# A change to a kernel

A Trainium2 kernel in raw Bass. Each change is traced through the code before it is run; then its result is given, and at the end why.

## The inputs

From the reference program:

~~~python
kernel_name = 'mk_seq_postln_d1_jaxref_r4_fa05a4'
~~~

The reference program's inputs, by name, type and shape:

~~~text
L0_attn_x: float32 [8, 1024, 256]
L0_attn_Wq: float32 [256, 256]
L0_attn_bq: float32 [256]
L0_attn_Wk: float32 [256, 256]
L0_attn_bk: float32 [256]
L0_attn_Wv: float32 [256, 256]
L0_attn_bv: float32 [256]
L0_attn_Wo: float32 [256, 256]
L0_attn_bo: float32 [256]
L0_ffn_router_w0: float32 [256, 32]
L0_ffn_wg0: float32 [32, 256, 128]
L0_ffn_wu0: float32 [32, 256, 128]
L0_ffn_wd0: float32 [32, 128, 256]
L0_ffn_router_w1: float32 [256, 32]
L0_ffn_wg1: float32 [32, 256, 128]
L0_ffn_wu1: float32 [32, 256, 128]
L0_ffn_wd1: float32 [32, 128, 256]
~~~

## The kernel

This version passes the check below. Parts that the changes do not touch are left out, as marked.

~~~python
import numpy as np
import concourse.bass as bass
from concourse import mybir
from contextlib import ExitStack
F32, BF16, I32, U32 = mybir.dt.float32, mybir.dt.bfloat16, mybir.dt.int32, mybir.dt.uint32
F32R = mybir.dt.float32r
ALU, ACT, AX = mybir.AluOpType, mybir.ActivationFunctionType, mybir.AxisListType
P = 128
L, D, H, DH = 1024, 256, 16, 16
DC = D // P
G = 4
HALF = 512
KC = L // P
UPB = H // G
STEPS = (L // HALF) * KC
SPB = UPB * STEPS
# ... lines 17 to 30 left out
NE, HID, NG, TOPK = 32, 128, 2, 2
RSQRT_SEED = 0x5F3759DF
def n_tiles(tokens):
    return (tokens * TOPK + NE * (P - 1)) // P
def const_layout(tiles):
    at, out = 0, {}
# ... lines 37 to 41 left out
def schedule(nb):
    b_jobs, a_jobs = {}, {}
    put = lambda jobs, t, k, *job: jobs.setdefault((t, k), []).append(job)
    for b in range(nb):
        start, end = SPB * b, SPB * (b + 1)
        for u in range(UPB):
            put(b_jobs, start + STEPS * u - 5, 0, "M", UPB * b + u)
        for c, at in enumerate((start - 46, start - 20)):
            for q in range(QUARTERS):
                put(b_jobs, at + q, 1, "Q", b, c, q)
# ... lines 52 to 69 stand in the diff
        for kk in range(TOPK):
            pool.indirect_dma_start(dram["list"], bass.IndirectOffsetOnAxis(ap=keep["listed"][:, kk, t:t + 1], axis=0),
                                    keep["token"][:, b * KC + t:b * KC + t + 1], None).then_inc(keep["s_list"], 16)
def attention_phase(nc, nb, dram, keep, cols):
# ... lines 74 to 80 stand in the diff
    for t in range(first, steps_end):
        for k in range(2):
            if 0 <= t < n_steps:
                for j in HEADS[2 * k:2 * k + 2]:
                    b_no[("S", t, j)] = nb_all
                    nb_all += 1
            for job in b_jobs.get((t, k), []):
                b_no[job] = nb_all
                nb_all += 1
            if 0 <= t + LEAD < n_steps:
                a_no[("A", t + LEAD, k)] = na_all
                na_all += 2
            for job in a_jobs.get((t, k), []):
                a_no[job] = na_all
                na_all += 1
    with ExitStack() as ctx:
        sb = lambda name, shape, dt=F32: ctx.enter_context(nc.sbuf_tensor(name + "_sb", shape, dt))
        ps = lambda name, shape: ctx.enter_context(nc.psum_tensor(name, shape, F32))
        sem = lambda name: ctx.enter_context(nc.semaphore(name))
        x_t = sb("x_t", [P, DC, L])
        w_q, w_k, w_v, w_o = (sb(n, [P, DC, D]) for n in ("w_q", "w_k", "w_v", "w_o"))
        bias = sb("bias", [P, 3, DC])
        bo_row = sb("bo_row", [P, D])
        trig = sb("trig", [P, 2, L])
        router = sb("router", [P, DC, NG * NE])
        feat_qk = sb("feat_qk", [P, 2, L])
        feat = [feat_qk[:, i, :] for i in range(2)]
        x1_t = feat_qk[:, :, :].rearrange("p n l -> p (n l)").rearrange("p (t c q) -> p t c q", c=DC, q=P)
        swapped = sb("swapped", [P, L])
        parts = [sb(f"parts_{n}", [P, NPART, L]) for n in "qk"]
        q_stack = [sb(f"q_stack{i}", [P, PAIRS_U, L]) for i in range(NSTK)]
        k_stack = [sb(f"k_stack{i}", [P, PAIRS_U, L]) for i in range(NSTK)]
# ... lines 113 to 115 left out
        row_max = sb("row_max", [P, 2, PAIRS_U * KC])
        max_parts = sb("max_parts", [P, 2, NPART, PAIRS_U * KC])
        max_rows = sb("max_rows", [G * KC * NPART, P])
        o_raw = sb("o_raw", [P, 2, HALF])
        o_feat = [sb(f"o_feat{i}", [P, DC, L]) for i in range(2)]
        o_den = sb("o_den", [P, DC, L])
        listed = keep["listed"]
# ... lines 123 to 129 stand in the diff
        shifted = sb("shifted", [P, KC * NG * NE + KC * NG])
        exps = shifted
        denom = sb("denom", [P, KC * NG])
        hot = [sb(f"hot{i}", [P, NG, KC, NE], BF16) for i in range(TOPK)]
        totals, incl = (sb(n, [P, NG * NE * KC]) for n in ("totals", "incl"))
        rank_of = logits[:, :, :].rearrange("p a e -> p (a e)")
        tri_bf, ones_bf = (sb(n, [P, P], BF16) for n in ("tri_bf", "ones_bf"))
# ... lines 137 to 139 left out
        s_par, s_xt, s_y = sem("parameters_in"), sem("x_t_in"), sem("y_in")
        s_set, s_ones = sem("constants_made"), sem("ones_made")
        s_bfill, s_bdrain = sem("b_filled"), sem("b_drained")
        s_afill, s_adrain = sem("a_filled"), sem("a_drained")
        s_pv, s_ocp = sem("pv_done"), sem("o_copied")
        s_den = sem("den_moved")
        s_oraw = sem("o_raw_out")
        s_swap, s_parts = sem("swapped_in"), sem("parts_out")
        s_pool, s_mask = sem("pool_step"), sem("upper_parts_made")
# ... lines 149 to 154 stand in the diff
        s_blank, s_cleared = sem("blank_out"), sem("list_cleared")
        s_list = keep["s_list"]
        block = ctx.enter_context(nc.Block())
        consts = keep["consts"]
        con = lambda name: consts[:, cols[name][0]:cols[name][0] + cols[name][1]]
        pool_no = {}
        k_step = lambda b, c: SPB * b + (-40, -14)[c]
        pool_order = []
        for b in range(nb):
            for c in range(DC):
# ... lines 165 to 177 stand in the diff
            at = pool_no[("split", (b, c))] + 3 * which
            n = b * DC + c
            f = feat[which]
            eng.wait_ge(s_bdrain, b_no[("QK"[which], b, c, QUARTERS - 1)] + 1)
            eng.wait_ge(s_swap, 16 * 2 * (2 * n + which + 1))
            eng.tensor_tensor(f[:, :], f[:, :], trig[:, 0, :], ALU.mult).then_inc(s_pool, 1)
            eng.tensor_tensor(swapped[:, :], swapped[:, :], trig[:, 1, :], ALU.mult).then_inc(s_pool, 1)
            eng.wait_ge(s_pool, at + 2)
            eng.tensor_tensor(f[:, :], f[:, :], swapped[:, :], ALU.add).then_inc(s_pool, 1)
        def lower(eng, b, c, which):
# ... lines 188 to 191 left out
            eng.tensor_tensor(parts[which][:, 1, :], feat[which][:, :], parts[which][:, 0, :],
                              ALU.subtract).then_inc(s_pool, 1)
        def upper(vec, b, c, which):
            n = b * DC + c
            vec.wait_ge(s_pool, pool_no[("split", (b, c))] + 3 * (which + 1))
# ... lines 197 to 199 left out
                              ALU.bitwise_and).then_inc(s_mask, 1)
        def norm_o(eng, b):
            at = pool_no[("norm_o", (b,))]
            eng.wait_ge(s_oraw, 16 * (G + 1) * UPB * (b + 1))
            eng.wait_ge(s_den, 16 * (2 + H) * (b + 1))
            for c in range(DC):
                o = o_feat[b % 2][:, c, :]
# ... lines 207 to 212 stand in the diff
            for dst, src in ((w_q, "w_q"), (bias, "bias"), (w_k, "w_k"), (consts, "consts"), (trig, "trig"), (w_v, "w_v"),
                             (w_o, "w_o"), (bo_row, "bo_row"), (router, "router")):
                sp.dma_start(dst[:], dram[src][:]).then_inc(s_par, 16)
            def swap(b, c, which):
                sp.wait_ge(s_bdrain, b_no[("QK"[which], b, c, QUARTERS - 1)] + 1)
                if which == 1:
                    sp.wait_ge(s_pool, pool_no[("split", (b, c))] + 3)
                elif (b, c) != (0, 0):
# ... lines 221 to 223 left out
            def parts_out(b, c, which):
                sp.wait_ge(s_pool, pool_no[("split", (b, c))] + 7 + which)
# ... lines 226 to 228 left out
            def stack(u):
# ... lines 230 to 232 left out
                if u >= NSTK:
                    sp.wait_ge(s_bfill, b_no[("S", STEPS * (u - NSTK + 1) - 1, HEADS[-1])] + 1)
# ... lines 235 to 253 left out
            def o_out(u):
                b, g = divmod(u, UPB)
                sp.wait_ge(s_ocp, 2 * (u + 1))
                if g == 0 and b >= 2:
                    sp.wait_ge(s_afill, a_no[("O", b - 2, KC - 1)] + 1)
# ... lines 259 to 270 left out
            def den_out(b):
# ... lines 272 to 276 left out
                for h in range(H):
                    lo = h % (P // DH) * DH
                    sp.dma_start(o_den[lo:lo + DH, h * DH // P, :],
                                 dram["inv"][b, h:h + 1, :].to_broadcast([DH, L])).then_inc(s_den, 16)
            def blank(i):
                tiles = dram["rows"].rearrange("(t p) w -> p t w", p=P)[:, i * BLANK:min((i + 1) * BLANK, n_tiles(nb * L)), :]
                if i == 0:
                    sp.wait_ge(s_ones, 2 * NSTK + 4)
                    sp.dma_start(dram["list"].rearrange("(p a w) o -> p a (w o)", p=P, w=D),
                                 keep["blank"][:, 0:D].bitcast(I32).unsqueeze(1).to_broadcast([P, NE * nb * L // (P * D), D])
                                 ).then_inc(s_cleared, 16)
                sp.dma_start(tiles, keep["blank"][:, :].unsqueeze(1).to_broadcast([P, tiles.shape[1], D + 2])
                             ).then_inc(s_blank, 16)
            def next_x(b):
                sp.wait_ge(s_bfill, max(b_no[("K", b - 1, 1, QUARTERS - 1)], b_no[("V", b - 1, KC - 1)]) + 1)
                sp.dma_start(x_t[:, :, :], dram["x_t"][b]).then_inc(s_xt, 16)
            def residual(b):
                if b:
                    sp.wait_ge(s_x1, 16 * b)
# ... lines 296 to 302 stand in the diff
            for i in range(n_blank):
                turns.append(((i + 1) * (n_steps - 8) / (n_blank + 1) + 0.5, 9, blank, (i,)))
            for b in range(nb):
                for c in range(DC):
                    t = k_step(b, c)
                    turns.append((t + 1, 0, swap, (b, c, 0)))
                    turns.append((t + 3, 0, swap, (b, c, 1)))
                    turns.append((t + 9, 0, parts_out, (b, c, 0)))
                    turns.append((t + 10, 0, parts_out, (b, c, 1)))
                    for g in (2 * c, 2 * c + 1):
                        u = UPB * b + g
                        turns.append((max(t + 11, STEPS * (u - 2) + 1), 1, stack, (u,)))
                turns.append((SPB * b + 43, 4, residual, (b,)))
                turns.append((SPB * (b + 1) + 4, 4, den_in, (b,)))
                turns.append((SPB * (b + 1) + 7, 4, den_out, (b,)))
                turns.append((SPB * (b + 1) + 36, 5, x1_out, (b,)))
                if b + 1 < nb:
                    turns.append((SPB * b + 3, 6, next_x, (b + 1,)))
            for u in range(n_units):
                turns.append((STEPS * u - 4, 2, max_row, (u,)))
                turns.append((STEPS * (u + 1) + 2, 3, o_out, (u,)))
            turns.sort(key=lambda x: (x[0], x[1]))
            for _, _, transfer, args in turns:
                transfer(*args)
            sp.wait_ge(s_x1, 16 * nb)
# ... lines 328 to 330 left out
        def _(pool):
# ... lines 332 to 341 left out
            pool.memset(keep["blank"][:, :], 0.0).then_inc(s_ones, 1)
            pool.wait_ge(s_ones, 2 * NSTK + 4)
            pool.wait_ge(s_par, 16 * 9)
            for _, name, args in pool_order:
                if name == "split" and args == (0, 0):
                    pool.wait_ge(s_pool, SPLIT_STEPS)
                elif name == "split":
                    rotate(pool, *args, 0)
                    rotate(pool, *args, 1)
                    lower(pool, *args, 0)
                    lower(pool, *args, 1)
                elif name == "bias_y":
                    b, = args
                    pool.wait_ge(s_y, 16 * (b + 1))
                    pool.tensor_tensor(y[:, :, :], y[:, :, :], bo_row[:, :].unsqueeze(1).to_broadcast([P, KC, D]),
# ... lines 357 to 362 stand in the diff
                    pool.wait_ge(s_cleared, 16)
                    list_tokens(pool, b, dram, keep)
        @block.scalar
        def _(act):
            filled = [0]
            def arrived():
# ... lines 369 to 371 left out
            def features(which, b, c, q):
# ... lines 373 to 375 left out
                elif q == 0:
                    act.wait_ge(s_pool, split_done(b * DC + c - 1))
                    if c == 1 and b >= 2:
                        act.wait_ge(s_afill, a_no[("L", b - 2)] + 1)
                act.activation(feat[which][:, q * QUARTER:(q + 1) * QUARTER], src[:, 0:QUARTER], ACT.Identity,
                               bias=bias[:, which, c:c + 1]).then_inc(s_bdrain, 1)
            def values(b, i):
                src = arrived()
                if b >= 2:
                    act.wait_ge(s_pv, SPB * (b - 1))
                act.activation(v_sb[b % 2][:, i * H * VW:(i + 1) * H * VW].rearrange("p (h d) -> p h d", d=VW)[:, :, 0:DH],
                               src[:, 0:D].rearrange("p (h d) -> p h d", d=DH), ACT.Copy).then_inc(s_bdrain, 1)
            def columns(b, i):
                src = arrived()
                act.wait_ge(s_pool, split_done(min((b + 2) * DC, nb * DC - 1)))
                if i == 0 and b == nb - 1:
                    act.wait_ge(s_afill, a_no[("L", b - 1)] + 1)
# ... lines 393 to 399 left out
            for t in range(first, steps_end):
                n = t - PV_LAG
                for k in range(2):
                    if 0 <= t < n_steps:
                        for j in HEADS[2 * k:2 * k + 2]:
# ... lines 405 to 407 left out
                            act.activation(probs[t % NPR][:, j, :], src[:, :], ACT.Exp,
                                           scale=float(DH) ** -0.5).then_inc(s_bdrain, 1)
                    for name, *args in b_jobs.get((t, k), []):
                        if name in ("Q", "K"):
                            features("QK".index(name), *args)
                        elif name == "V":
                            values(*args)
                        elif name == "T":
                            columns(*args)
                        else:
                            maxima_rows(*args)
                if 0 <= n < n_steps and n % KC == KC - 1:
                    done = n // KC
                    act.wait_ge(s_pv, n + 1)
                    if done >= 2 and done % 2 == 0:
# ... lines 423 to 428 stand in the diff
        @block.tensor
        def _(pe):
            b_next, a_next = [0], [0]
            def b_tile():
                n = b_next[0]
                b_next[0] += 1
                if n >= NBR:
# ... lines 436 to 452 left out
                ins.then_inc(s_bfill, 1)
            def values(b, i):
                out = b_tile()
                for dc in range(DC):
                    ins = pe.matmul(out[:, 0:D], x_t[:, dc, i * P:(i + 1) * P], w_v[:, dc, :],
                                    start=dc == 0, stop=dc == DC - 1)
# ... lines 459 to 465 stand in the diff
                        ins = pe.transpose(out[:, at:at + P], y[:, 2 * i + a, dc * P:(dc + 1) * P], con("ident"))
                ins.then_inc(s_bfill, 1)
            def maxima_rows(u):
                out = b_tile()
                pe.wait_ge(s_max, MAX_STEPS * (u + 1))
                pe.transpose(out[0:G * KC * NPART, 0:P], max_parts[:, :, :, :].rearrange("p s i n -> p (s i n)"),
# ... lines 472 to 479 left out
            def route(b):
                out = a_tile()
                pe.wait_ge(s_bdrain, b_no[("T", b, KC // 2 - 1)] + 1)
                for i in range(KC):
                    for dc in range(DC):
                        ins = pe.matmul(out[:, i * NG * NE:(i + 1) * NG * NE], x1_t[:, i, dc, :], router[:, dc, :],
                                        start=dc == 0, stop=dc == DC - 1)
                ins.then_inc(s_afill, 1)
            def count(b, lhs):
                out = a_tile()
                pe.wait_ge(s_route, ROUTE_STEPS * (b + 1))
                for kk in range(TOPK):
                    ins = pe.matmul(out[:, :], lhs[:, :], hot[kk][:, :, :, :].rearrange("p g t e -> p (g t e)"),
                                    start=kk == 0, stop=kk == TOPK - 1)
# ... lines 494 to 514 left out
            def pv(t):
# ... lines 516 to 518 left out
                pe.wait_ge(s_bdrain, b_no[("S", t, HEADS[-1])] + 1)
                if t % SPB == 0:
# ... lines 521 to 531 left out
            for t in range(first, steps_end):
                ta = t + LEAD
                for k in range(2):
                    for kh in range(2):
                        if 0 <= ta < n_steps:
                            score(ta, 1 - k, kh)
                        if 0 <= t < n_steps:
                            score_t(t, HEADS[2 * k + kh])
                    if k == 0 and 0 <= t - PV_LAG < n_steps:
                        pv(t - PV_LAG)
                    for name, *args in b_jobs.get((t, k), []):
                        if name in ("Q", "K"):
                            features("QK".index(name), *args)
                        elif name == "V":
                            values(*args)
                        elif name == "T":
                            columns(*args)
                        else:
                            maxima_rows(*args)
                    for name, *args in a_jobs.get((t, k), []):
                        if name == "O":
                            project_out(*args)
                        elif name == "L":
                            route(*args)
                        else:
                            count(*args, ones_bf if name == "S" else tri_bf)
        @block.vector
        def _(vec):
# ... lines 560 to 564 left out
            def add_heads(b, i):
                src = arrived()
                vec.wait_ge(s_pool, pool_no[("bias_y", (b,))] + 1)
                vec.tensor_tensor(y[:, i, :], src[:, 0:D], y[:, i, :], ALU.add).then_inc(s_adrain, 1)
# ... lines 569 to 571 left out
            def take_totals(b):
                src = arrived()
                vec.tensor_copy(totals[:, :].rearrange("p (g e t) -> p g t e", g=NG, t=KC),
                                src[:, :].rearrange("p (g t e) -> p g t e", g=NG, t=KC)).then_inc(s_adrain, 1)
            def take_ranks(b):
                src = arrived()
                vec.tensor_copy(rank_of[:, :], src[:, :]).then_inc(s_adrain, 1)
            def split_max(u):
                vec.wait_ge(s_adrain, a_no[("A", STEPS * (u + 1) - 1, 1)] + 2)
                if u:
                    vec.wait_ge(s_max, MAX_STEPS * u)
# ... lines 583 to 586 left out
                vec.wait_ge(s_max, MAX_STEPS * u + 1)
                vec.tensor_scalar(max_parts[:, :, 0, :].bitcast(I32), row_max[:, :, :].bitcast(I32), TOP12, None,
                                  ALU.bitwise_and).then_inc(s_max, 1)
                vec.wait_ge(s_max, MAX_STEPS * u + 2)
                vec.tensor_tensor(max_parts[:, :, 1, :], row_max[:, :, :], max_parts[:, :, 0, :],
                                  ALU.subtract).then_inc(s_max, 1)
# ... lines 593 to 596 left out
            def recip(b):
                vec.wait_ge(s_den, 16 * ((2 + H) * b + 1))
                vec.reciprocal(den[:, :], den[:, :]).then_inc(s_recip, 1)
                yield 6
            def norm(b):
                at = NORM_STEPS * b
                vec.wait_ge(s_adrain, a_no[("O", b, KC - 1)] + 1)
                for i in range(KC):
                    vec.bn_stats(stats[:, i, :], y[:, i, :]).then_inc(s_norm, 1)
                    yield 3
                vec.wait_ge(s_norm, at + KC)
                for i in range(KC):
                    vec.bn_aggr(mean_var[:, i, :], stats[:, i, :]).then_inc(s_norm, 1)
                    yield 1
# ... lines 611 to 620 stand in the diff
                vec.wait_ge(s_adrain, a_no[("L", b)] + 1)
                for i in range(n):
                    vec.max(top_val[:, i, :], logits[:, i, :]).then_inc(s_top, 1)
                    yield 1
                vec.wait_ge(s_top, at + n)
                vec.tensor_tensor(shifted[:, 0:n * NE].rearrange("p (a e) -> p a e", e=NE), logits[:, :, :],
                                  top_val[:, :, 0:1].to_broadcast([P, n, NE]), ALU.subtract).then_inc(s_top, 1)
                yield 6
                vec.tensor_tensor(shifted[:, n * NE:], top_val[:, :, 1], top_val[:, :, 0], ALU.subtract).then_inc(s_top, 1)
                yield 1
                for i in range(n):
                    vec.max_index(top_idx[:, i, :], top_val[:, i, :], logits[:, i, :]).then_inc(s_top, 1)
                    yield 1
# ... lines 634 to 658 stand in the diff
                                      keep["expert"][:, kk, :, tile].unsqueeze(3).to_broadcast([P, NG, KC, NE]),
                                      ALU.is_equal).then_inc(s_route, 1)
# ... lines 661 to 693 stand in the diff
                vec.tensor_reduce(keep["rank"][:, 1, :, tile], rr, AX.X, ALU.add).then_inc(s_rank, 1)
                yield 6
                vec.wait_ge(s_rank, at + 9)
                if b:
                    vec.wait_ge(s_list, 16 * TOPK * KC * b)
                vec.scalar_tensor_tensor(listed[:, :, :], keep["expert"][:, :, 0, tile], float(nb * L),
                                         keep["rank"][:, :, 0, tile], ALU.mult, ALU.add).then_inc(s_rank, 1)
                yield 1
            chores = [(STEPS * u - 6, 0, split_max(u)) for u in range(n_units)]
            for b in range(nb):
                for c in range(DC):
                    if b or c:
# ... lines 706 to 712 stand in the diff
                    ready = [x for x in chores if x[0] <= t and (room > 0 or x[1] == 0)]
                    if not ready:
                        break
                    chore = min(ready, key=lambda x: (x[1] != 0, x[0]))
                    cost = next(chore[2], None)
                    if cost is None:
                        chores.remove(chore)
# ... lines 720 to 722 left out
            vec.memset(keep["count"][:, :, :], 0.0).then_inc(s_set, 1)
            vec.tensor_scalar(keep["token"][:, :], con("iota")[:, 0:nb * KC], float(P), con("pid"), ALU.mult,
                              ALU.add)
# ... lines 726 to 732 left out
            for t in range(first, steps_end):
                if t == n_steps + 6:
                    vec.wait_ge(s_pool, pool_no[("norm_o", (nb - 1,))])
                    norm_o(vec, nb - 1)
                ta = t + LEAD
                if 0 <= ta < n_steps:
                    u, i = divmod(ta, STEPS)
                    if i == 0 and u >= 2:
                        vec.wait_ge(s_max, MAX_STEPS * (u - 1))
                for k in range(2):
                    for kh in range(2):
                        if 0 <= ta < n_steps:
# ... lines 745 to 748 left out
                    for name, *args in a_jobs.get((t, k), []):
                        if name == "O":
                            add_heads(*args)
                        elif name == "L":
                            take_logits(*args)
                        elif name == "S":
                            take_totals(*args)
                        else:
                            take_ranks(*args)
            for _, _, chore in sorted(chores, key=lambda x: x[0]):
                for _ in chore:
                    pass
def inverse_root(vec, s_done, at, var, rstd, half_var, scratch):
    vec.tensor_scalar(half_var[:, :], var, EPS, None, ALU.add).then_inc(s_done, 1)
    yield 1
    vec.wait_ge(s_done, at + 1)
    vec.tensor_scalar(rstd[:, :].bitcast(I32), half_var[:, :].bitcast(I32), 1, None, ALU.arith_shift_right).then_inc(s_done, 1)
    yield 1
    vec.wait_ge(s_done, at + 2)
    vec.tensor_scalar(rstd[:, :].bitcast(I32), rstd[:, :].bitcast(I32), -1.0, float(RSQRT_SEED), ALU.mult, ALU.add).then_inc(s_done, 1)
    yield 1
    for i in range(3):
        vec.wait_ge(s_done, at + 3 + 3 * i)
        vec.tensor_tensor(scratch[:, :], rstd[:, :], rstd[:, :], ALU.mult).then_inc(s_done, 1)
        yield 1
        vec.wait_ge(s_done, at + 4 + 3 * i)
        vec.scalar_tensor_tensor(scratch[:, :], scratch[:, :], -0.5, half_var[:, :], ALU.mult, ALU.mult).then_inc(s_done, 1)
        yield 1
        vec.wait_ge(s_done, at + 5 + 3 * i)
        vec.scalar_tensor_tensor(rstd[:, :], scratch[:, :], 1.5, rstd[:, :], ALU.add, ALU.mult).then_inc(s_done, 1)
        yield 1
def tables(tiles):
    cols, width = const_layout(tiles)
    out = np.zeros((P, width), np.float32)
    trig = np.zeros((P, 2, L), np.float32)
    put = lambda name, v: out.__setitem__((slice(None), slice(cols[name][0], cols[name][0] + cols[name][1])), v)
    inv_freq = (np.float32(1.0) / np.float32(10000.0) ** (np.arange(0, DH, 2, dtype=np.float32) / np.float32(DH))).astype(np.float32)
    angle = (np.arange(L, dtype=np.float32)[:, None] * inv_freq[None, :]).astype(np.float32).T
# ... lines 787 to 789 left out
    put("ident", np.eye(P, dtype=np.float32))
    put("tri", np.triu(np.ones((P, P), np.float32), 1))
    put("iota", np.arange(cols["iota"][1], dtype=np.float32)[None, :])
    put("scan", (np.arange(NG * NE * KC) % KC != 0).astype(np.float32)[None, :])
    put("pid", np.arange(P, dtype=np.float32)[:, None])
    return out, trig
def host_arrays(inp, nb):
# ... lines 797 to 799 left out
    out = {
        "x_t": np.ascontiguousarray(x.transpose(0, 2, 1).reshape(nb, DC, P, L).transpose(0, 2, 1, 3)),
        "x": np.ascontiguousarray(x.reshape(nb, KC, P, D).transpose(0, 2, 1, 3)),
        "w_q": chunks(inp["attn_Wq"].T[:, by_dim]),
        "w_k": chunks(inp["attn_Wk"].T[:, by_dim]),
        "w_v": chunks(inp["attn_Wv"].T),
        "w_o": chunks(inp["attn_Wo"].T),
        "bias": np.ascontiguousarray(np.stack([inp["attn_bq"][by_dim], inp["attn_bk"][by_dim], inp["attn_bv"]])
# ... lines 808 to 811 left out
    out["consts"], out["trig"] = tables(n_tiles(nb * L))
# ... lines 813 to 817 left out
def expert_phase(nc, nb, dram, keep, cols):
    tokens = nb * L
# ... lines 820 to 823 left out
    NC = TOPK * NXS
    ACC_STEP = 10
    CHORE = 4
    PAIRS = TOPK * TT
# ... lines 828 to 837 left out
    with ExitStack() as ctx:
        sb = lambda name, shape, dt=F32: ctx.enter_context(nc.sbuf_tensor(name + "_sb", shape, dt))
        ps = lambda name, shape: ctx.enter_context(nc.psum_tensor(name, shape, F32))
        sem = lambda name: ctx.enter_context(nc.semaphore(name))
        consts = keep["consts"]
# ... lines 843 to 847 left out
        spread = [sb(f"spread{i}", [P, TOPK, D + 2]) for i in range(NXS)]
        meta = sb("meta", [P, TT, TOPK, 2])
# ... lines 850 to 856 left out
        back = [spread[i // TOPK][:, i % TOPK, 0:D] for i in range(NC)]
        NB = min(TT, NE * DC * 2 * HID // (TOPK * D))
        last = w_gu[1][:, 0:NB * TOPK * D].rearrange("p (n k d) -> p n k d", n=NB, k=TOPK)
# ... lines 860 to 868 left out
        pos_f = sb("pos_f", [P, TOPK, TT])
        pos = sb("pos", [P, TOPK, NG, TT], I32)
# ... lines 871 to 880 left out
        s_wgu = [[sem(f"w_gu_in{g}_{c}") for c in range(WCHUNK)] for g in range(NG)]
        s_wd = [[sem(f"w_d_in{g}_{c}") for c in range(WCHUNK)] for g in range(NG)]
        s_route = sem("routing_step")
        s_tab, s_owner = sem("owners_transposed"), sem("owners_ready")
        s_ids = [sem(f"ids_in{i}") for i in range(NID)]
        s_gx = [sem(f"x_rows_in{i}") for i in range(NXG)]
        s_list_in = [sem(f"list_rows_in{i}") for i in range(NXG)]
        s_xt, s_xc = sem("x_transposed"), sem("x_cols_made")
        s_gu, s_silu, s_hid = sem("gate_up_done"), sem("gate_made"), sem("hidden_made")
        s_ht, s_htc, s_down, s_yr = sem("hidden_transposed"), sem("hidden_t_made"), sem("down_done"), sem("y_rows_made")
        s_yout = [sem(f"y_out{i}") for i in range(NY)]
        s_placed = [sem(f"y_placed{i}") for i in range(NY)]
        s_acc = [sem(f"acc_in{b}") for b in range(nb)]
        s_back = [sem(f"back_in{i}") for i in range(NC)]
        s_add = sem("row_added")
        s_xs = [sem(f"spread_in{i}") for i in range(NXS)]
        s_meta = sem("meta_made")
        s_list = [sem(f"listed{i}") for i in range(NXS)]
        s_last = [sem(f"last_in{i}") for i in range(NB)]
        s_both = sem("choices_added")
        s_norm, s_stat = sem("norm_step"), sem("row_statistics")
        s_scales, s_fin, s_out = sem("scales_ready"), sem("normalised"), keep["s_out"]
# ... lines 903 to 918 left out
        def spread_out(eng, t):
            if t >= 0:
                eng.wait_ge(s_list[t % NXS], 16 * TOPK * (t // NXS + 1))
        def load_ids(sp, n):
            if n == 0:
                sp.wait_ge(s_owner, 1)
                sp.wait_ge(keep["s_list"], 16 * TOPK * KC * nb)
# ... lines 926 to 929 left out
            sp.dma_start(ids[:, n:n + 1], dram["list"][bass.ds(at, P), :]).then_inc(s_ids[n % NID], 16)
        def load_spread(sp, t):
            spread_out(sp, t - NXS)
            sp.dma_start(spread[t % NXS][:, :, 0:D],
                         dram["x1"][t * P:(t + 1) * P, :].unsqueeze(1).to_broadcast([P, TOPK, D])).then_inc(s_xs[t % NXS], 16)
# ... lines 935 to 942 left out
        def load_last(sp, t):
# ... lines 944 to 946 left out
            sp.dma_start(last[:, t % NB, :, :],
                         dram["y"][1][lo:lo + P * TOPK, :].rearrange("(p k) d -> p k d", k=TOPK)).then_inc(s_last[t % NB], 16)
# ... lines 949 to 958 left out
        def _(sp):
# ... lines 960 to 966 left out
            for n in range(N):
# ... lines 968 to 985 left out
                for b in range(nb):
                    if n == NT + 2 + ACC_STEP * b:
                        if b == 0:
                            sp.wait_ge(s_gu, NT)
                        sp.dma_start(acc[:, b * KC:(b + 1) * KC, :],
                                     dram["x1"][b * L:(b + 1) * L, :].rearrange("(t p) d -> p t d", p=P)).then_inc(s_acc[b], 16)
# ... lines 992 to 995 left out
        def _(pool):
# ... lines 997 to 1002 left out
            def spread_rows(t):
                pool.wait_ge(s_xs[t % NXS], 16 * (t // NXS + 1))
                pool.wait_ge(s_meta, t + 1)
                for kk in range(TOPK):
                    pool.indirect_dma_start(dram["rows"], bass.IndirectOffsetOnAxis(ap=pos[:, kk, 1, t:t + 1], axis=0),
                                            spread[t % NXS][:, kk, :], None).then_inc(s_list[t % NXS], 16)
# ... lines 1009 to 1012 left out
            def fetch(a):
                g, t, kk = adds[a]
# ... lines 1015 to 1020 left out
                pool.indirect_dma_start(back[a % NC], None, dram["y"][g],
                                        bass.IndirectOffsetOnAxis(ap=pos[:, kk, g, t:t + 1], axis=0)).then_inc(s_back[a % NC], 16)
# ... lines 1023 to 1032 left out
            for t in range(TT):
                pool.wait_ge(s_last[t % NB], 16 * (t // NB + 1))
                pool.tensor_tensor(last[:, t % NB, 0, :], last[:, t % NB, 0, :], last[:, t % NB, 1, :],
                                   ALU.add).then_inc(s_both, 1)
        @block.scalar
        def _(act):
# ... lines 1039 to 1052 left out
            for b in range(nb):
                act.wait_ge(s_scales, b + 1)
                for i in range(KC):
                    t = b * KC + i
                    act.activation(acc[:, t, :], acc[:, t, :], ACT.Identity, bias=shift2[:, b % 2, i:i + 1],
                                   scale=rstd2[:, b % 2, i:i + 1]).then_inc(s_fin, 1)
# ... lines 1059 to 1063 left out
        def _(pe):
            def owners():
                pe.wait_ge(s_route, OWNER_STEPS)
# ... lines 1067 to 1105 left out
            expert = {}
# ... lines 1107 to 1122 left out
        def _(vec):
            done = [0]
            def step(ins, chained=True):
                ins.then_inc(s_route, 1)
                done[0] += 1
                if chained:
                    vec.wait_ge(s_route, done[0])
# ... lines 1130 to 1135 left out
                                               keep["expert"][:, kk, g, tiles].unsqueeze(2).to_broadcast([P, n, NE]), ALU.is_equal))
# ... lines 1137 to 1153 left out
                step(vec.tensor_copy(meta[:, :, :, 1], keep["weight"][:, :, 1, :].rearrange("p k t -> p t k")))
# ... lines 1155 to 1159 left out
            step(vec.tensor_scalar(n_int[:, :, :], keep["count"][:, :, :], float(P - 1), None, ALU.add))
# ... lines 1161 to 1188 left out
            chores = positions(0)
            def tile_work(n):
                if n < N:
# ... lines 1192 to 1194 left out
                    vec.tensor_tensor(hidden[n % 2][:, :], gate[n % 2][:, :], ps_g[n % 2][:, HID:2 * HID],
                                      ALU.mult).then_inc(s_hid, 1)
# ... lines 1197 to 1202 left out
                if 2 <= n:
# ... lines 1204 to 1208 left out
                    else:
                        row = x_rows[m % NXG]
                        vec.tensor_tensor(place[m % NY][:, :], row[:, D:D + 1], slot[:, m - NT:m - NT + 1], ALU.max)
                        vec.tensor_scalar(y_rows[m % NY][:, :], ps_y[m % 2][:, 0:D], row[:, D + 1:D + 2], None,
                                          ALU.mult).then_inc(s_yr, 1)
            def add(a):
                g, t, kk = adds[a]
# ... lines 1216 to 1219 left out
                vec.scalar_tensor_tensor(acc[:, t, :], back[a % NC], keep["weight"][:, kk, g, t:t + 1], acc[:, t, :],
                                         ALU.mult, ALU.add).then_inc(s_add, 1)
# ... lines 1222 to 1230 left out
            def scales(b):
                two = b % 2
                at = (KC + 12) * b
                stats, mean_var, rstd, shift = stats2[:, two], mean_var2[:, two], rstd2[:, two], shift2[:, two]
# ... lines 1235 to 1237 left out
                for i in range(KC):
                    vec.bn_aggr(mean_var[:, i, :], stats[:, i, :]).then_inc(s_norm, 1)
                    yield
                vec.wait_ge(s_norm, at + KC)
                yield from inverse_root(vec, s_norm, at + KC, mean_var[:, :, 1], rstd, half_var2[:, two], newton2[:, two])
                vec.wait_ge(s_norm, at + KC + 12)
                vec.scalar_tensor_tensor(shift[:, :], mean_var[:, :, 0], -1.0, rstd[:, :], ALU.mult, ALU.mult).then_inc(s_scales, 1)
# ... lines 1245 to 1251 left out
            for t in range(TT):
                vec.wait_ge(s_both, t + 1)
                vec.tensor_tensor(acc[:, t, :], acc[:, t, :], last[:, t % NB, 0, :], ALU.add).then_inc(s_add, 1)
# ... lines 1255 to 1265 left out
def build(nc, nb, a):
    tokens = nb * L
    cols, width = const_layout(n_tiles(tokens))
    with ExitStack() as ctx:
        sb = lambda name, shape, dt=F32: ctx.enter_context(nc.sbuf_tensor(name + "_sb", shape, dt))
        keep = {
            "rank": sb("rank", [P, TOPK, NG, nb * KC]),
            "expert": sb("expert", [P, TOPK, NG, nb * KC]),
            "weight": sb("weight", [P, TOPK, NG, nb * KC]),
            "count": sb("count", [P, NG, NE]),
# ... lines 1276 to 1279 left out
            "s_list": ctx.enter_context(nc.semaphore("tokens_listed")),
            "s_out": ctx.enter_context(nc.semaphore("out_written")),
        }
        dram = dict(a)
        dram["parts"] = nc.dram_tensor("parts_dram", [nb * DC, 2, NPART, P, L], F32, kind="Internal").ap()
        dram["den"] = nc.dram_tensor("den_dram", [nb, H, L], F32, kind="Internal").ap()
        dram["inv"] = nc.dram_tensor("inv_dram", [nb, H, L], F32, kind="Internal").ap()
        listed = n_tiles(tokens) * P
        dram["list"] = nc.dram_tensor("list_dram", [NE * tokens, 1], I32, kind="Internal").ap()
        dram["rows"] = nc.dram_tensor("rows_dram", [listed, D + 2], F32, kind="Internal").ap()
        dram["y"] = [nc.dram_tensor(f"y_dram{g}", [listed + g * tokens * TOPK, D], F32, kind="Internal").ap()
                     for g in range(NG)]
        dram["x1"] = nc.dram_tensor("x1_dram", [tokens, D], F32, kind="Internal").ap()
        attention_phase(nc, nb, dram, keep, cols)
        expert_phase(nc, nb, dram, keep, cols)
def kernel(**inputs):
# ... lines 1296 to 1300 left out
    args = {name: nc.dram_tensor(name, v.shape, mybir.dt.from_np(v.dtype), kind="ExternalInput").ap()
            for name, v in arrays.items()}
    args["out"] = nc.dram_tensor("out", (nb, L, D), F32, kind="ExternalOutput").ap()
    build(nc, nb, args)
    return run_bass_kernel_spmd(nc, [arrays], core_ids=[0]).results[0]["out"]
~~~

## The check

Each version is built for the chip and then run in the instruction-level simulator with its race detector on. The run must end, and the outputs must be finite and agree with the reference within bounds. A version can fail by a data race, a semaphore race, a deadlock, NaN or inf, wrong values, a read of memory that it has not written, or a refusal by the build. The simulator fills memory that was never written with NaN and refuses most reads of bytes that still belong to an earlier tile.

## Change 1, to the kernel above

~~~diff
--- before.py
+++ after.py
@@ -52,18 +52,18 @@
                 put(b_jobs, at + QUARTERS + q, 1, "K", b, c, q)
         for i in range(KC):
             put(b_jobs, start - 7 + i, 1, "V", b, i)
-            put(a_jobs, end + 10 + i, 1, "O", b, i)
+            put(a_jobs, end + 13 + i, 1, "O", b, i)
         for i in range(KC // 2):
             put(b_jobs, end + 37 + i, 0, "T", b, i)
         put(a_jobs, end + 42, 0, "L", b)
-        put(a_jobs, end + 62, 0, "S", b)
-        put(a_jobs, end + 62, 1, "R", b)
+        put(a_jobs, end + 66, 0, "S", b)
+        put(a_jobs, end + 66, 1, "R", b)
     return b_jobs, a_jobs
 BLANK = 4
 QUARTERS = 4
 QUARTER = L // QUARTERS
 HEADS = (0, 2, 1, 3)
-MAX_STEPS, NORM_STEPS, TOP_STEPS, ROUTE_STEPS, RANK_STEPS = 3, 3 * KC + 12, 2 * KC * NG + 2, 8, 10
+MAX_STEPS, NORM_STEPS, TOP_STEPS, ROUTE_STEPS, RANK_STEPS = 3, 2 * KC + 13, 2 * KC * NG + 2, 8, 10
 SPLIT_STEPS = 8
 def list_tokens(pool, b, dram, keep):
     for t in range(KC):
@@ -74,7 +74,7 @@
     b_jobs, a_jobs = schedule(nb)
     n_steps = SPB * nb
     first = min(b_jobs)[0]
-    steps_end = n_steps + 64
+    steps_end = n_steps + 68
     n_units = UPB * nb
     n_blank = -(-n_tiles(nb * L) // BLANK)
     b_no, a_no, nb_all, na_all = {}, {}, 0, 0
@@ -123,7 +123,7 @@
         den = sb("den", [P, H * L // P])
         y = sb("y", [P, KC, D])
         stats, mean_var = sb("stats", [P, KC, 6]), sb("mean_var", [P, KC, 2])
-        rstd, half_var, newton = (sb(n, [P, KC]) for n in ("rstd", "half_var", "newton"))
+        rstd, half_var, newton, shift = (sb(n, [P, KC]) for n in ("rstd", "half_var", "newton", "shift"))
         logits = sb("logits", [P, KC * NG, NE])
         top_val = sb("top_val", [P, KC * NG, 8])
         top_idx = sb("top_idx", [P, KC * NG, 8], U32)
@@ -149,6 +149,7 @@
         s_stack = [sem(f"stack_in{i}") for i in range(NSTK)]
         s_mrow = sem("max_rows_in")
         s_max, s_recip, s_norm = sem("max_parts_made"), sem("reciprocals_made"), sem("norm_step")
+        s_scaled = sem("rows_scaled")
         s_top, s_route, s_rank = sem("top2_step"), sem("route_step"), sem("rank_step")
         s_x1 = sem("x1_out")
         s_eexp = sem("router_exp")
@@ -165,13 +166,15 @@
                 pool_order.append((k_step(b, c), "split", (b, c)))
             pool_order.append((SPB * b + 44, "bias_y", (b,)))
             pool_order.append((SPB * (b + 1) + 6, "norm_o", (b,)))
+            pool_order.append((SPB * (b + 1) + 57, "choose", (b,)))
+            pool_order.append((SPB * (b + 1) + 68, "rank_sums", (b,)))
             if b < nb - 1:
                 pool_order.append((SPB * (b + 2) + 14, "list", (b,)))
         pool_order.sort(key=lambda x: x[0])
         count = 0
         for _, name, args in pool_order:
             pool_no[(name, args)] = count
-            count += {"split": SPLIT_STEPS, "bias_y": 1, "norm_o": 2 * DC, "list": 0}[name]
+            count += {"split": SPLIT_STEPS, "bias_y": 1, "norm_o": 2 * DC, "choose": 0, "rank_sums": 0, "list": 0}[name]
         norm_o_done = lambda b: pool_no[("norm_o", (b,))] + 2 * DC
         split_done = lambda n: pool_no[("split", divmod(n, DC))] + SPLIT_STEPS
         def rotate(eng, b, c, which):
@@ -207,6 +210,37 @@
                 eng.tensor_tensor(o, o, o_den[:, c, :], ALU.mult).then_inc(s_pool, 1)
                 eng.wait_ge(s_pool, at + 2 * c + 1)
                 eng.tensor_scalar(o, o, bias[:, 2, c:c + 1], None, ALU.add).then_inc(s_pool, 1)
+        def choose(pool, b):
+            n = KC * NG
+            at = ROUTE_STEPS * b
+            tile = slice(b * KC, (b + 1) * KC)
+            by = lambda x: x.rearrange("p (t g) -> p g t", g=NG)
+            pool.wait_ge(s_route, at + 2)
+            pool.tensor_scalar(keep["weight"][:, 0, :, tile], by(denom[:, :]), 0.5, None, ALU.mult).then_inc(s_route, 1)
+            for kk in range(TOPK):
+                pool.tensor_copy(keep["expert"][:, kk, :, tile], by(top_idx[:, :, kk])).then_inc(s_route, 1)
+            pool.wait_ge(s_route, at + 5)
+            pool.tensor_tensor(keep["weight"][:, 1, :, tile], by(exps[:, n * NE:]),
+                               keep["weight"][:, 0, :, tile], ALU.mult).then_inc(s_route, 1)
+        def rank_sums(pool, b):
+            at = RANK_STEPS * b
+            get = lambda x: x.rearrange("p (g e t) -> p g e t", g=NG, t=KC)
+            rr = rank_of[:, :].rearrange("p (g t e) -> p g t e", g=NG, t=KC)
+            ii = incl[:, :].rearrange("p (g t e) -> p g t e", g=NG, t=KC)
+            pool.wait_ge(s_rank, at + 1)
+            pool.tensor_tensor(totals[:, :], incl[:, :], totals[:, :], ALU.subtract).then_inc(s_rank, 1)
+            pool.wait_ge(s_rank, at + 2)
+            pool.tensor_tensor(get(totals[:, :]), get(totals[:, :]),
+                              keep["count"][:, :, :].unsqueeze(3).to_broadcast([P, NG, NE, KC]), ALU.add).then_inc(s_rank, 1)
+            pool.wait_ge(s_rank, at + 3)
+            pool.tensor_tensor(keep["count"][:, :, :], keep["count"][:, :, :],
+                              get(incl[:, :])[:, :, :, KC - 1], ALU.add).then_inc(s_rank, 1)
+            pool.wait_ge(s_rank, at + 4)
+            pool.tensor_tensor(rr, rr, get(totals[:, :]).rearrange("p g e t -> p g t e"), ALU.add).then_inc(s_rank, 1)
+            pool.wait_ge(s_rank, at + 5)
+            pool.tensor_tensor(ii, rr, hot[0][:, :, :, :], ALU.mult).then_inc(s_rank, 1)
+            pool.wait_ge(s_rank, at + 6)
+            pool.tensor_tensor(rr, rr, hot[1][:, :, :, :], ALU.mult).then_inc(s_rank, 1)
         @block.sync
         def _(sp):
             sp.dma_start(x_t[:, :, :], dram["x_t"][0]).then_inc(s_xt, 16)
@@ -296,7 +330,7 @@
                     sp.wait_ge(s_bfill, b_no[("T", b - 1, KC // 2 - 1)] + 1)
                 sp.dma_start(y[:, :, :], dram["x"][b]).then_inc(s_y, 16)
             def x1_out(b):
-                sp.wait_ge(s_norm, NORM_STEPS * (b + 1))
+                sp.wait_ge(s_scaled, KC * (b + 1))
                 sp.dma_start(dram["x1"][b * L:(b + 1) * L, :].rearrange("(t p) d -> p t d", p=P),
                              y[:, :, :]).then_inc(s_x1, 16)
             turns = []
@@ -357,6 +391,10 @@
                                        ALU.add).then_inc(s_pool, 1)
                 elif name == "norm_o" and args != (nb - 1,):
                     norm_o(pool, *args)
+                elif name == "choose":
+                    choose(pool, *args)
+                elif name == "rank_sums":
+                    rank_sums(pool, *args)
                 elif name == "list":
                     b, = args
                     pool.wait_ge(s_rank, RANK_STEPS * (b + 1))
@@ -423,6 +461,12 @@
                         act.wait_ge(s_oraw, 16 * (G + 1) * (done // 2))
                     act.activation(o_raw[:, done % 2, :], ps_o[:, :], ACT.Copy).then_inc(s_ocp, 1)
                 for b in range(nb):
+                    i = t - SPB * (b + 1) - 32
+                    if 0 <= i < KC // 2:
+                        act.wait_ge(s_norm, NORM_STEPS * (b + 1))
+                        for a in (2 * i, 2 * i + 1):
+                            act.activation(y[:, a, :], y[:, a, :], ACT.Identity, bias=shift[:, a:a + 1],
+                                           scale=rstd[:, a:a + 1]).then_inc(s_scaled, 1)
                     if t == SPB * (b + 1) + 54:
                         act.wait_ge(s_top, TOP_STEPS * (b + 1))
                         act.activation(exps[:, :], shifted[:, :], ACT.Exp).then_inc(s_eexp, 1)
@@ -459,7 +503,7 @@
                 ins.then_inc(s_bfill, 1)
             def columns(b, i):
                 out = b_tile()
-                pe.wait_ge(s_norm, NORM_STEPS * (b + 1))
+                pe.wait_ge(s_scaled, KC * (b + 1))
                 for a in range(2):
                     for dc in range(DC):
                         at = (a * DC + dc) * P
@@ -611,10 +655,8 @@
                 vec.wait_ge(s_norm, at + 2 * KC)
                 yield from inverse_root(vec, s_norm, at + 2 * KC, mean_var[:, :, 1], rstd, half_var, newton)
                 vec.wait_ge(s_norm, at + 2 * KC + 12)
-                for i in range(KC):
-                    vec.tensor_scalar(y[:, i, :], y[:, i, :], mean_var[:, i, 0:1], rstd[:, i:i + 1],
-                                      ALU.subtract, ALU.mult).then_inc(s_norm, 1)
-                    yield 3
+                vec.scalar_tensor_tensor(shift[:, :], mean_var[:, :, 0], -1.0, rstd[:, :], ALU.mult, ALU.mult).then_inc(s_norm, 1)
+                yield 1
             def top2(b):
                 n = KC * NG
                 at = TOP_STEPS * b
@@ -634,25 +676,15 @@
             def route(b):
                 n = KC * NG
                 at = ROUTE_STEPS * b
-                tile = slice(b * KC, (b + 1) * KC)
-                by = lambda x: x.rearrange("p (t g) -> p g t", g=NG)
                 vec.wait_ge(s_eexp, b + 1)
                 vec.tensor_reduce(denom[:, :], exps[:, 0:n * NE].rearrange("p (a e) -> p a e", e=NE), AX.X, ALU.add).then_inc(s_route, 1)
                 yield 6
                 vec.wait_ge(s_route, at + 1)
                 vec.reciprocal(denom[:, :], denom[:, :]).then_inc(s_route, 1)
                 yield 1
-                vec.wait_ge(s_route, at + 2)
-                vec.tensor_scalar(keep["weight"][:, 0, :, tile], by(denom[:, :]), 0.5, None, ALU.mult).then_inc(s_route, 1)
-                yield 1
-                vec.wait_ge(s_route, at + 3)
-                vec.tensor_tensor(keep["weight"][:, 1, :, tile], by(exps[:, n * NE:]),
-                                  keep["weight"][:, 0, :, tile], ALU.mult).then_inc(s_route, 1)
-                yield 1
-                for kk in range(TOPK):
-                    vec.tensor_copy(keep["expert"][:, kk, :, tile], by(top_idx[:, :, kk])).then_inc(s_route, 1)
-                    yield 1
-                vec.wait_ge(s_route, at + 6)
+            def marks(b):
+                tile = slice(b * KC, (b + 1) * KC)
+                vec.wait_ge(s_route, ROUTE_STEPS * b + 6)
                 for kk in range(TOPK):
                     vec.tensor_tensor(hot[kk][:, :, :, :],
                                       con("iota")[:, 0:NE].unsqueeze(1).unsqueeze(1).to_broadcast([P, NG, KC, NE]),
@@ -661,33 +693,14 @@
                     yield 6
             def ranks(b):
                 at = RANK_STEPS * b
-                tile = slice(b * KC, (b + 1) * KC)
-                get = lambda x: x.rearrange("p (g e t) -> p g e t", g=NG, t=KC)
-                rr = rank_of[:, :].rearrange("p (g t e) -> p g t e", g=NG, t=KC)
-                ii = incl[:, :].rearrange("p (g t e) -> p g t e", g=NG, t=KC)
                 vec.wait_ge(s_adrain, a_no[("R", b)] + 1)
                 vec.tensor_tensor_scan(incl[:, :], con("scan"), totals[:, :], 0.0, ALU.mult, ALU.add).then_inc(s_rank, 1)
                 yield 6
-                vec.wait_ge(s_rank, at + 1)
-                vec.tensor_tensor(totals[:, :], incl[:, :], totals[:, :], ALU.subtract).then_inc(s_rank, 1)
-                yield 6
-                vec.wait_ge(s_rank, at + 2)
-                vec.tensor_tensor(get(totals[:, :]), get(totals[:, :]),
-                                  keep["count"][:, :, :].unsqueeze(3).to_broadcast([P, NG, NE, KC]), ALU.add).then_inc(s_rank, 1)
-                yield 6
-                vec.wait_ge(s_rank, at + 3)
-                vec.tensor_tensor(keep["count"][:, :, :], keep["count"][:, :, :],
-                                  get(incl[:, :])[:, :, :, KC - 1], ALU.add).then_inc(s_rank, 1)
-                yield 6
-                vec.wait_ge(s_rank, at + 4)
-                vec.tensor_tensor(rr, rr, get(totals[:, :]).rearrange("p g e t -> p g t e"), ALU.add).then_inc(s_rank, 1)
-                yield 6
-                vec.wait_ge(s_rank, at + 5)
-                vec.tensor_tensor(ii, rr, hot[0][:, :, :, :], ALU.mult).then_inc(s_rank, 1)
-                yield 6
-                vec.wait_ge(s_rank, at + 6)
-                vec.tensor_tensor(rr, rr, hot[1][:, :, :, :], ALU.mult).then_inc(s_rank, 1)
-                yield 6
+            def ranks_of_choices(b):
+                at = RANK_STEPS * b
+                tile = slice(b * KC, (b + 1) * KC)
+                rr = rank_of[:, :].rearrange("p (g t e) -> p g t e", g=NG, t=KC)
+                ii = incl[:, :].rearrange("p (g t e) -> p g t e", g=NG, t=KC)
                 vec.wait_ge(s_rank, at + 7)
                 vec.tensor_reduce(keep["rank"][:, 0, :, tile], ii, AX.X, ALU.add).then_inc(s_rank, 1)
                 yield 6
@@ -706,7 +719,7 @@
                         chores += [(k_step(b, c) + 5, 0, split_upper(b, c, 0)), (k_step(b, c) + 8, 0, split_upper(b, c, 1))]
                 end = SPB * (b + 1)
                 chores += [(end + 5, 1, recip(b)), (end + 18, 2, norm(b)), (end + 43, 3, top2(b)),
-                           (end + 55, 4, route(b)), (end + 63, 5, ranks(b))]
+                           (end + 55, 4, route(b)), (end + 61, 4, marks(b)), (end + 67, 5, ranks(b)), (end + 74, 6, ranks_of_choices(b))]
             def between(t):
                 room = 2 if 0 <= t + LEAD < n_steps else 1 << 30
                 while True:
~~~

### Trace

1. Inventory, in diff order.
 - `schedule`: "O" jobs go from `end + 10 + i` to `end + 13 + i`, "S" and "R" from `end + 62` to `end + 66`. `NORM_STEPS` becomes 2*KC + 13. `steps_end` becomes n_steps + 68.
 - New SBUF tile `shift` [P, KC]; new semaphore `s_scaled`.
 - `pool_order` gains "choose" (end + 57) and "rank_sums" (end + 68), each adding 0 to the `s_pool` numbering.
 - New GpSimd functions `choose` (`s_route`; weight, expert) and `rank_sums` (`s_rank`; totals, incl, count, rank_of).
 - `x1_out` and `columns` wait on `s_scaled` instead of `s_norm`.
 - ScalarE scales `y` at t = end + 32 to end + 35.
 - `norm` on VectorE ends with one write of `shift` in place of KC writes of `y`.
 - `route` is cut into `route` and `marks`; `ranks` into `ranks` and `ranks_of_choices`.
 - Chores: `norm` stays at end + 18; `marks` end + 61, `ranks` end + 67, `ranks_of_choices` end + 74.

2. Constants: L = 1024, KC = 8, UPB = 16 // 4 = 4, STEPS = 2 * 8 = 16, SPB = 64. For batch 0, end = 64.

3. Moved "O" jobs. Old places: t = 74 to 81, at k = 1. New places: t = 77 to 84, at k = 1. On VectorE each becomes `add_heads(*args)` from `for name, *args in a_jobs.get((t, k), [])`, and that function ends in `.then_inc(s_adrain, 1)`. Who reads all eight? `norm` opens with `vec.wait_ge(s_adrain, a_no[("O", b, KC - 1)] + 1)`, and the list still says `(end + 18, 2, norm(b))`, which is t = 82. Under the old schedule the last "O" was at t = 81, before 82. Under the new one the jobs i = 5, 6, 7 fall at t = 82, 83, 84.

4. Can `s_adrain` reach that value without VectorE's later instructions? `a_no` is numbered in step order: two for each "A" and one for each job in `a_jobs`. The printed consumers of these tiles are all in the vector block: `add_heads`, `take_totals` and `take_ranks` each increment `s_adrain` there, and "O" goes only to `add_heads` in that block. `a_no[("O", 0, 7)] + 1` therefore counts the completion of `add_heads(0, 7)`, a VectorE instruction built at t = 84.

5. Is the wait of `norm(0)` really built before t = 84? `between(t)` takes `ready = [x for x in chores if x[0] <= t and (room > 0 or x[1] == 0)]`, then `next(chore[2], None)`. The first `next` runs the generator to its first yield, so the wait and the first `bn_stats` are emitted at once. What could hold it back?
 - `recip(0)` is ready at t = 69 and has a single yield, so it is gone long before 82.
 - `split_max(u)` comes at 16u - 6: 74 for u = 5 and 90 for u = 6. None falls at 82 to 84.
 - `split_upper` for (1, 1) is at k_step 50, hence 55 and 58; for (2, 0), if present, at 93.
 - There is no earlier batch, so no rank chore is pending.
 - `room = 2 if 0 <= t + LEAD < n_steps else 1 << 30` starts positive on each call.
 So `norm(0)` is picked in the first call at t = 82, at latest in the calls at 83. The calls of `between` stand in left-out lines; they are inside the step loop, since the chores must run there and the tail loop only drains leftovers.

6. Consequence: the VectorE stream holds the wait for `add_heads(0, 7)`, then `bn_stats`, and only afterwards `add_heads(0, 5)` or (0, 6), and (0, 7). The Trainium skill states that VectorE's queue is strict FIFO, and each engine has one instruction stream and program counter. A wait at the head blocks everything behind it. The increment it needs is behind it, so it is never met. At t = 82 `add_heads(0, 5)` may be built before or after the call; (0, 7) at t = 84 is behind in both cases.

7. Does the same hold for the last batch? There room is 1 << 30, so at t = n_steps + 18 the whole `norm` is emitted, with "O" 6 and 7 still to come. If nb were 1 this is the same case. Every nb meets it.

8. Remaining places. `s_norm`: 16 from `bn_stats` and `bn_aggr`, 12 from `inverse_root`, 1 from `shift` make 29 = 2*8 + 13. The `shift` wait at + 28 covers `rstd`. ScalarE computes y*rstd + shift with shift = -mean*rstd, the same normalisation, eight rows over four steps, matching `KC * (b + 1)`.

9. Reuse of `rstd` and `shift` by `norm(b + 1)`: it waits for `add_heads(b + 1)`, which waits `bias_y`, then `s_y`; `residual` waits `s_x1`, and `x1_out` waits `s_scaled`. ScalarE's reads are therefore earlier.

10. `s_route`: reduce 1, reciprocal 2, `choose` 3, 4, 5 and then 6, `marks` 7, 8 = ROUTE_STEPS. `choose` reads `top_idx` after at + 2, which follows `s_eexp`, which follows all of `s_top`. `top2(b + 1)` overwrites it only after `marks(b)` has waited for at + 6, since chores run in order of their time.

11. `s_rank`: scan 1, `rank_sums` 2 to 7, then `ranks_of_choices` waits at + 7. Each GpSimd step waits for the one before, and all operands are SBUF, so no PSUM rule is touched. The first `rank_sums` step waits for the scan, which waited for "R"; `hot` was written earlier on VectorE and counted in `s_route` before PE's count. Nothing fails here.

12. Pool order for a batch: `choose` at end + 57, `rank_sums` end + 68, `norm_o(b + 1)` end + 70, "list" end + 78. The `s_pool` numbers do not move, since both new entries add 0. VectorE's wait at n_steps + 6 counts only earlier increments. `take_totals` at end + 66 needs `marks` from end + 61, built before it when room allows. No second cycle is visible.

13. Weighing: the arithmetic of the new code is sound, but VectorE waits at t = end + 18 for its own `add_heads` at end + 20. This self-wait lies in program order and holds on every schedule, already for batch 0, before any output exists. The forecast is a deadlock. The residual doubt is the unseen call of `between`.

Verdict before the run: it deadlocks (chance of passing: 4 in 100).

### Result

The version deadlocked.

~~~text
DeadlockException: Deadlock detected!
simulate(): machine quiescent with 41 timeline(s) still parked — deadlock:
  core 0 I-11382: parked on SemWait { wait: SyncWait { sync_type: semaphore, id: 110, ant_name: Some("a_drained"), wait_mode: sem_ge_imm, wait_value: Some(424), wait_reg: None }, receive_overhead_ns: 29 }
  core 0 I-1362: parked on SemWait { wait: SyncWait { sync_type: semaphore, id: 108, ant_name: Some("b_drained"), wait_mode: sem_ge_imm, wait_value: Some(402), wait_reg: None }, receive_overhead_ns: 8 }
  core 0 I-22518: parked on SemWait { wait: SyncWait { sync_type: semaphore, id: 110, ant_name: Some("a_drained"), wait_mode: sem_ge_imm, wait_value: Some(436), wait_reg: None }, receive_overhead_ns: 7 }
~~~

## Trying a fix

Steps 3 to 6 found this fault. I-22518 waiting for a_drained 436 is likely norm(0): 4 * (85 + LEAD) + 8 gives 436 if the unprinted LEAD is 22. The 424 and 402 waits are likely downstream. norm has to start after "O" at end + 20.

~~~diff
--- before.py
+++ after.py
@@ -719,5 +719,5 @@
                         chores += [(k_step(b, c) + 5, 0, split_upper(b, c, 0)), (k_step(b, c) + 8, 0, split_upper(b, c, 1))]
                 end = SPB * (b + 1)
-                chores += [(end + 5, 1, recip(b)), (end + 18, 2, norm(b)), (end + 43, 3, top2(b)),
+                chores += [(end + 5, 1, recip(b)), (end + 21, 2, norm(b)), (end + 43, 3, top2(b)),
                            (end + 55, 4, route(b)), (end + 61, 4, marks(b)), (end + 67, 5, ranks(b)), (end + 74, 6, ranks_of_choices(b))]
             def between(t):
~~~

At end + 21 every add_heads of the batch stands ahead of the wait of norm, the same one-step distance as in the passing kernel. The risk is at the other end: ScalarE waits for norm at end + 32. About nineteen turns of between are needed, which fit in eleven steps even at two turns a step, though narrowly. A hidden race in the steps handed to GpSimd remains possible, but their printed waits chain. Chance of passing: 85 in 100.

The patched version passed the check.

The run confirms that starting `norm` at `end + 21` ends the deadlock, with finite outputs that agree with the reference within bounds; it was not run on a chip. The patch cures the fault and keeps all of the change. It gives up three steps of the distance to ScalarE's wait at end + 32. The turns of `between` counted in the forecast, and so how narrow that distance is, rest on left-out lines and stay unproven; so does `LEAD` = 22.

## Why change 1 failed

The deciding rule is that an in-order engine cannot wait for an increment that it issues later. It comes from the code and from the Trainium skill's page "PSUM — Partial Sum Buffer", which gives VectorE a strict FIFO queue, so a chip would hang too. Before the change the schedule protected these lines: the last "O" stood at end + 17 and `norm` at end + 18, one step behind it.

The trace in hindsight. The forecast was right. Steps 3 to 6 decided it, and they hold. Step 5 rested on left-out lines for the calls of `between`; the deadlock with waits parked on `a_drained` agrees with it. The clean readings of `s_norm`, `s_route` and `s_rank` in steps 8 to 11 agree with the patched version, which passed with those counts untouched.

To carry over. When a change moves jobs of a step-built schedule later, compare the last of them with the step of each chore on the same engine that waits for their count: an in-order engine cannot wait for an increment it issues afterwards.
